# A change to a kernel

A Trainium2 kernel in Tile for eight cores. Each change is traced through the code before it is run; then its result is given, and at the end why.

## The inputs

From the reference program:

~~~python
kernel_name = 'mk_metaformer_d1_conv_nchw512_r4_9ae4a3'
~~~

The reference program's inputs, by name, type and shape, before any split over the cores:

~~~text
x: bfloat16 [16, 128, 48, 48]
L0_conv_norm_w: bfloat16 [128]
L0_conv_norm_b: bfloat16 [128]
L0_conv_fc1_w: bfloat16 [128, 8]
L0_conv_fc1_b: bfloat16 [8]
L0_conv_fc2_w: bfloat16 [8, 128]
L0_conv_fc2_b: bfloat16 [128]
L0_conv_Win: bfloat16 [4, 32, 64]
L0_conv_conv_w: bfloat16 [4, 32, 1, 3, 3]
L0_conv_conv_b: bfloat16 [4, 32]
L0_conv_Wx: bfloat16 [4, 10, 32]
L0_conv_Wdt: bfloat16 [4, 32, 8]
L0_conv_dt_bias: bfloat16 [4, 32]
L0_conv_A_log: bfloat16 [4, 32, 1]
L0_conv_Dp: bfloat16 [4, 32]
L0_conv_onorm_w: bfloat16 [4, 32]
L0_conv_onorm_b: bfloat16 [4, 32]
L0_conv_Wout: bfloat16 [4, 32, 32]
L0_conv_proj_w: bfloat16 [128, 128]
L0_conv_proj_b: bfloat16 [128]
L0_conv_skip_scale: bfloat16 [1]
L0_ffn_gate_weight: bfloat16 [128, 16]
L0_ffn_w1: bfloat16 [16, 128, 128]
L0_ffn_b1: bfloat16 [16, 128]
L0_ffn_w2: bfloat16 [16, 128, 128]
L0_ffn_b2: bfloat16 [16, 128]
~~~

## The kernel

This version passes the check below.

~~~python
import numpy as np
import ml_dtypes
from concourse import mybir, bass
BF = mybir.dt.bfloat16
H = mybir.dt.float16
F32 = mybir.dt.float32
I32 = mybir.dt.int32
AF = mybir.ActivationFunctionType
ALU = mybir.AluOpType
AX = mybir.AxisListType
W = 48
S = 2304
NT = 18
NE = 16
TOPK = 288
ROUNDS = 10
def input_shard_spec():
    return {"x": (("core_a", "core_b", "hbm"), None, None, None)}
def kernel(tc, ins, outs):
    nc = tc.nc
    out = outs[0]
    v, sc, gp, pe, sy = nc.vector, nc.scalar, nc.gpsimd, nc.tensor, nc.sync
    bf = ml_dtypes.bfloat16
    eye = np.eye(128, dtype=np.float32)
    blk = np.kron(np.eye(4, dtype=np.float32), np.ones((32, 32), np.float32))
    cmats = np.concatenate(
        [
            eye,
            eye - 1.0 / 128,
            eye - blk / 32,
            blk,
            np.ones((128, 128), np.float32),
            np.full((128, 1), 1.0 / 128, np.float32),
            np.kron(np.eye(4, dtype=np.float32), np.full((32, 1), 1.0 / 32, np.float32)),
        ],
        axis=1,
    ).astype(bf)
    cdram = nc.inline_tensor(cmats, name="cmats")
    steps_np = np.zeros((128, ROUNDS, 3, NE), np.float32)
    for r in range(ROUNDS):
        for j in range(3):
            steps_np[:, r, j, :] = (j + 1) * 4.0 ** -(r + 1)
    sdram = nc.inline_tensor(steps_np.reshape(128, -1), name="steps")
    from contextlib import ExitStack
    with ExitStack() as es:
        cp = es.enter_context(tc.sbuf_pool(name="consts", bufs=1))
        wp = es.enter_context(tc.sbuf_pool(name="work", bufs=1))
        pp = es.enter_context(tc.psum_pool(name="ps", bufs=3))
        pa = es.enter_context(tc.psum_pool(name="acc", bufs=2))
        def ps_tile():
            return pp.tile([128, 2, 512], F32, name="ps", tag="ps")
        def acc_tile():
            return pa.tile([128, 512], F32, name="acc", tag="acc")
        xb = []
        for b in range(2):
            t = cp.tile([128, S], BF, name=f"x{b}")
            sy.dma_start(t[:], ins["x"][b].rearrange("c h w -> c (h w)"))
            xb.append(t)
        cm = cp.tile([128, cmats.shape[1]], BF, name="cm")
        sc.dma_start(cm[:], cdram[:])
        ident = cm[:, 0:128]
        cen = cm[:, 128:256]
        gcen = cm[:, 256:384]
        bmask = cm[:, 384:512]
        ones = cm[:, 512:640]
        r128 = cm[:, 640:641]
        r32 = cm[:, 641:645]
        stp = cp.tile([128, ROUNDS, 3, NE], F32, name="stp")
        sy.dma_start(stp[:].rearrange("p r j e -> p (r j e)"), sdram[:])
        NV = 9
        names = [
            ("L0_conv_norm_w", None),
            ("L0_conv_norm_b", None),
            ("L0_conv_conv_b", "k d -> (k d)"),
            ("L0_conv_dt_bias", "k d -> (k d)"),
            ("L0_conv_A_log", "k d n -> (k d n)"),
            ("L0_conv_Dp", "k d -> (k d)"),
            ("L0_conv_onorm_w", "k d -> (k d)"),
            ("L0_conv_onorm_b", "k d -> (k d)"),
            ("L0_conv_proj_b", None),
            ("L0_conv_fc2_b", None),
        ]
        NR = len(names)
        rows = cp.tile([NR + NE, 128], BF, name="rows")
        for i, (n, pat) in enumerate(names):
            src = ins[n][:]
            if pat:
                src = src.rearrange(pat)
            (sy if i % 2 else sc).dma_start(rows[i : i + 1, :], src.unsqueeze(0))
        sy.dma_start(rows[NR : NR + NE, :], ins["L0_ffn_b1"][:])
        rps = pp.tile([128, 32], BF, name="rps", tag="ps")
        pe.transpose(rps[:, 0 : NR + NE], rows[:], ident[0 : NR + NE, 0 : NR + NE])
        vec = cp.tile([128, NR + NE], F32, name="vec")
        v.tensor_copy(vec[:], rps[:, 0 : NR + NE])
        col = lambda i: vec[:, i : i + 1]
        nw, nb, cb, dtb, alog, dpv, onw, onb, pb, f2b = [col(i) for i in range(NR)]
        b1 = [col(NR + e) for e in range(NE)]
        nega = cp.tile([128, 1], F32, name="nega")
        sc.activation(nega[:], alog, AF.Exp)
        v.tensor_scalar(nega[:], nega[:], -1.0, None, ALU.mult)
        wink = cp.tile([128, 64], BF, name="wink")
        sy.dma_start(wink[:], ins["L0_conv_Win"][:].rearrange("k d e -> (k d) e"))
        cwb = cp.tile([128, 288], BF, name="cwb")
        for k in range(4):
            (sy if k % 2 else sc).dma_start(
                cwb[32 * k : 32 * k + 32, :],
                ins["L0_conv_conv_w"][k].rearrange("d o a b -> (d o a b)").partition_broadcast(32),
            )
        wcv = cp.tile([128, 4, 9, 32], H, name="wcv")
        gp.memset(wcv[:], 0.0)
        for k in range(4):
            s = slice(32 * k, 32 * k + 32)
            v.tensor_tensor(
                wcv[s, k],
                wink[s, 0:32].unsqueeze(1).broadcast_to([32, 9, 32]),
                cwb[s].rearrange("p (d t) -> p t d", t=9),
                ALU.mult,
            )
        bexp = lambda ap: ap.unsqueeze(1).broadcast_to([128, 4, 32])
        m4 = lambda ap: ap.rearrange("p (k d) -> p k d", k=4)
        wz = cp.tile([128, 128], H, name="wz")
        v.tensor_tensor(m4(wz[:]), bexp(wink[:, 32:64]), m4(bmask), ALU.mult)
        wok = cp.tile([128, 32], BF, name="wok")
        sy.dma_start(wok[:], ins["L0_conv_Wout"][:].rearrange("k d e -> (k d) e"))
        wo = cp.tile([128, 128], H, name="wo")
        v.tensor_tensor(m4(wo[:]), bexp(wok[:]), m4(bmask), ALU.mult)
        wxr = cp.tile([32, 128], BF, name="wxr")
        gp.memset(wxr[:], 0.0)
        wdtT = cp.tile([32, 32], BF, name="wdtT")
        wxT = cp.tile([128, 2], F32, name="wxT")
        wxTb = cp.tile([128, 2], BF, name="wxTb")
        for k in range(4):
            (sy if k % 2 else sc).dma_start(wxr[8 * k : 8 * k + 8, 32 * k : 32 * k + 32], ins["L0_conv_Wx"][k, 0:8, :])
            (sc if k % 2 else sy).dma_start(wdtT[8 * k : 8 * k + 8, :], ins["L0_conv_Wdt"][k].rearrange("d r -> r d"))
            (sy if k % 2 else sc).dma_start(wxTb[32 * k : 32 * k + 32, :], ins["L0_conv_Wx"][k, 8:10, :].rearrange("r d -> d r"))
        v.tensor_copy(wxT[:], wxTb[:])
        dps = ps_tile()
        pe.matmul(dps[:, 0, 0:32], wxr[:], wdtT[:], start=True, stop=True)
        wd = cp.tile([128, 128], H, name="wd")
        v.tensor_tensor(m4(wd[:]), bexp(dps[:, 0, 0:32]), m4(bmask), ALU.mult)
        wB = cp.tile([128, 128], H, name="wB")
        v.tensor_scalar(wB[:], bmask, wxT[:, 0:1], None, ALU.mult)
        wC = cp.tile([128, 128], H, name="wC")
        v.tensor_scalar(wC[:], bmask, wxT[:, 1:2], None, ALU.mult)
        gcd = cp.tile([128, 128], H, name="gcd")
        v.tensor_scalar(gcd[:], gcen, dpv, None, ALU.mult)
        pwr = cp.tile([128, 128], BF, name="pwr")
        sy.dma_start(pwr[:], ins["L0_conv_proj_w"][:])
        pw = cp.tile([128, 128], H, name="pw")
        v.tensor_scalar(pw[:], pwr[:], nw, None, ALU.mult)
        pwm = cp.tile([128, 1], F32, name="pwm")
        v.tensor_reduce(pwm[:], pw[:], AX.X, ALU.add)
        v.tensor_scalar(pwm[:], pwm[:], 1.0 / 128, None, ALU.mult)
        pwc = cp.tile([128, 128], H, name="pwc")
        v.tensor_scalar(pwc[:], pw[:], pwm[:], None, ALU.subtract)
        nbb = cp.tile([128, 1], BF, name="nbb")
        v.tensor_copy(nbb[:], nb)
        bps = ps_tile()
        pe.matmul(bps[:, 0, 0:1], pwr[:], nbb[:], start=True, stop=True)
        bias = cp.tile([128, 1], F32, name="bias")
        v.tensor_tensor(bias[:], bps[:, 0, 0:1], pb, ALU.add)
        biasb = cp.tile([128, 1], BF, name="biasb")
        v.tensor_copy(biasb[:], bias[:])
        bps2 = ps_tile()
        pe.matmul(bps2[:, 0, 0:1], cen, biasb[:], start=True, stop=True)
        biasc = cp.tile([128, 1], F32, name="biasc")
        v.tensor_copy(biasc[:], bps2[:, 0, 0:1])
        fc1 = cp.tile([128, 8], BF, name="fc1")
        sy.dma_start(fc1[:], ins["L0_conv_fc1_w"][:])
        fc2 = cp.tile([8, 128], BF, name="fc2")
        sy.dma_start(fc2[:], ins["L0_conv_fc2_w"][:])
        f1bb = cp.tile([8, 1], BF, name="f1bb")
        sy.dma_start(f1bb[:], ins["L0_conv_fc1_b"][:].unsqueeze(1))
        f1b = cp.tile([8, 1], F32, name="f1b")
        v.tensor_copy(f1b[:], f1bb[:])
        f2h = cp.tile([128, 1], F32, name="f2h")
        v.tensor_scalar(f2h[:], f2b, 0.5, None, ALU.mult)
        skb = cp.tile([128, 1], BF, name="skb")
        sy.dma_start(skb[:], ins["L0_conv_skip_scale"][:].partition_broadcast(128))
        skh = cp.tile([128, 1], F32, name="skh")
        v.tensor_scalar(skh[:], skb[:], 0.5, None, ALU.mult)
        gw = cp.tile([128, NE], BF, name="gw")
        sy.dma_start(gw[:], ins["L0_ffn_gate_weight"][:])
        w1 = cp.tile([128, NE, 128], BF, name="w1")
        sy.dma_start(w1[:], ins["L0_ffn_w1"][:].rearrange("e d f -> d e f"))
        w2 = cp.tile([128, NE, 128], BF, name="w2")
        sc.dma_start(w2[:], ins["L0_ffn_w2"][:].rearrange("e f d -> f e d"))
        b2 = cp.tile([NE, 128], BF, name="b2")
        sy.dma_start(b2[:], ins["L0_ffn_b2"][:])
        def rsqrt_small(tag, vps, n, scale, eps, split):
            a = wp.tile([128, n], F32, name="rv", tag="rv" + tag, bufs=2)
            v.tensor_scalar(a[:], vps, scale, eps, ALU.mult, ALU.add)
            y = wp.tile([128, n], F32, name="ry", tag="ry" + tag, bufs=2)
            v.tensor_scalar(y[:].bitcast(I32), a[:].bitcast(I32), 1, None, ALU.logical_shift_right)
            v.tensor_scalar(y[:].bitcast(I32), y[:].bitcast(I32), -1.0, 1597463007.0, ALU.mult, ALU.add)
            t = wp.tile([128, n], F32, name="rt", tag="rt" + tag, bufs=2)
            r = wp.tile([128, n], BF if split else H, name="rr", tag="rr" + tag, bufs=2)
            for it in range(3):
                v.tensor_tensor(t[:], y[:], y[:], ALU.mult)
                v.scalar_tensor_tensor(t[:], t[:], -0.5, a[:], ALU.mult, ALU.mult)
                v.scalar_tensor_tensor(r[:] if it == 2 and not split else y[:], t[:], 1.5, y[:], ALU.add, ALU.mult)
            if not split:
                return [r]
            v.tensor_copy(r[:], y[:])
            rl = wp.tile([128, n], BF, name="rl", tag="rl" + tag, bufs=2)
            v.tensor_tensor(rl[:], y[:], r[:], ALU.subtract)
            return [r, rl]
        def p2(ps):
            return ps[:, :, 0:384]
        def s2(ap, c):
            return ap[:, 768 * c : 768 * c + 768].rearrange("p (j n) -> p j n", j=2)
        def layer_norm(tag, b, fill, evac_bias, scale, eps, groups, apply, first=False):
            xc = wp.tile([128, S], F32 if first else H, name="xc", tag="da" if first else "xc", bufs=1)
            sq = wp.tile([128, S], BF, name="sq", tag="sq", bufs=1)
            vps = acc_tile()
            for c in range(3):
                ps = ps_tile()
                fill(ps, c)
                if evac_bias is None:
                    sc.activation(s2(xc[:], c), p2(ps), AF.Copy)
                else:
                    sc.activation(s2(xc[:], c), p2(ps), AF.Identity, bias=evac_bias)
                sl = slice(768 * c, 768 * c + 768)
                v.tensor_tensor(sq[:, sl], xc[:, sl], xc[:, sl], ALU.mult)
                rhs = r128 if groups == 1 else r32
                for i in range(6 * c, 6 * c + 6):
                    pe.matmul(vps[:, groups * i : groups * i + groups], sq[:, 128 * i : 128 * i + 128], rhs, start=True, stop=True)
            r = rsqrt_small(tag, vps[:, 0 : NT * groups], NT * groups, scale, eps, first)
            for c in range(3):
                ps = ps_tile()
                for i in range(6):
                    t = 6 * c + i
                    dst = slice(128 * (i % 3), 128 * (i % 3) + 128)
                    if groups == 1:
                        for ri, rr in enumerate(r):
                            pe.matmul(
                                ps[:, i // 3, dst],
                                rr[:, t : t + 1].broadcast_to([128, 128]),
                                ident,
                                start=ri == 0,
                                stop=ri == len(r) - 1,
                            )
                    else:
                        for k in range(4):
                            pe.matmul(
                                ps[32 * k : 32 * k + 32, i // 3, dst],
                                r[0][:, 4 * t + k : 4 * t + k + 1].broadcast_to([128, 32]),
                                ident,
                                start=True,
                                stop=True,
                                tile_position=(0, 32 * k),
                            )
                apply(c, s2(xc[:], c), ps)
        every = []
        for b in range(2):
            every.append(nc.dram_tensor(f"every{b}", [8, 128, S], BF))
        def front(b):
            x = xb[b]
            xw = wp.tile([128, S], H, name="xw", tag="xw", bufs=1)
            xp = wp.tile([128, 50, 52], H, name="xp", tag="xp", bufs=2)
            gp.memset(xp[:], 0.0)
            zs = wp.tile([128, 3], F32, name="zs", tag="zs", bufs=2)
            def fill1(ps, c):
                for j in range(2):
                    o = 768 * c + 384 * j
                    pe.matmul(ps[:, j, 0:384], cen, x[:, o : o + 384], start=True, stop=True)
            def apply1(c, xc, ps):
                v.scalar_tensor_tensor(
                    s2(xw[:], c), xc, nw, p2(ps), ALU.mult, ALU.mult, accum_out=zs[:, c : c + 1]
                )
                gp.tensor_scalar(
                    xp[:, 1 + 16 * c : 17 + 16 * c, 2:50],
                    xw[:, 768 * c : 768 * c + 768].rearrange("p (h w) -> p h w", w=W),
                    1.0,
                    nb,
                    ALU.mult,
                    ALU.add,
                )
            layer_norm("a", b, fill1, None, 1.0 + 1e-5, 1e-11, 1, apply1, first=True)
            zm = wp.tile([128, 1], F32, name="zm", tag="zm", bufs=2)
            v.tensor_reduce(zm[:], zs[:], AX.X, ALU.add)
            zb = wp.tile([128, 1], BF, name="zb", tag="zb", bufs=2)
            v.tensor_scalar(zb[:], zm[:], 1.0 / S, nb, ALU.mult, ALU.add)
            a1 = acc_tile()
            pe.matmul(a1[0:8, 0:1], fc1[:], zb[:], start=True, stop=True)
            h1 = wp.tile([8, 1], BF, name="h1", tag="h1", bufs=2)
            sc.activation(h1[:], a1[0:8, 0:1], AF.Relu, bias=f1b[:])
            a2 = acc_tile()
            pe.matmul(a2[:, 0:1], fc2[:], h1[:], start=True, stop=True)
            se = wp.tile([128, 1], F32, name="se", tag="se", bufs=2)
            sc.activation(se[:], a2[:, 0:1], AF.Tanh, bias=f2h[:], scale=0.5)
            v.scalar_tensor_tensor(se[:], se[:], 1.0, skh[:], ALU.add, ALU.mult)
            def win(k, q, dy, dx):
                p0 = dx + 1
                if k == 0:
                    return xp[:, 8 * q + dy : 8 * q + dy + 8, p0 : p0 + 48]
                if k == 1:
                    return xp[:, 40 - 8 * q + dy : 48 - 8 * q + dy, p0 : p0 + 48][:, ::-1, ::-1]
                xt = xp[:].rearrange("p h w -> p w h")
                if k == 2:
                    return xt[:, p0 + 8 * q : p0 + 8 * q + 8, dy : dy + 48]
                return xt[:, p0 + 40 - 8 * q : p0 + 48 - 8 * q, dy : dy + 48][:, ::-1, ::-1]
            u = wp.tile([128, S], H, name="u", tag="u", bufs=1)
            sz = wp.tile([128, S], H, name="sz", tag="sz", bufs=1)
            for c in range(3):
                ps = ps_tile()
                for j in range(2):
                    q = 2 * c + j
                    for t in range(9):
                        for k in range(4):
                            pe.matmul(
                                ps[32 * k : 32 * k + 32, j, 0:384],
                                wcv[:, k, t, :],
                                win(k, q, t // 3, t % 3),
                                start=t == 0,
                                stop=t == 8,
                                tile_position=(0, 32 * k),
                            )
                sc.activation(s2(u[:], c), p2(ps), AF.Silu, bias=cb)
            for c in range(3):
                ps = ps_tile()
                for j in range(2):
                    q = 2 * c + j
                    for k in range(4):
                        pe.matmul(
                            ps[32 * k : 32 * k + 32, j, 0:384],
                            wz[:, 32 * k : 32 * k + 32],
                            win(k, q, 1, 1),
                            start=True,
                            stop=True,
                            tile_position=(0, 32 * k),
                        )
                sc.activation(s2(sz[:], c), p2(ps), AF.Silu)
            de = wp.tile([128, S], BF, name="de", tag="de", bufs=1)
            du = wp.tile([128, S], BF, name="du", tag="du", bufs=1)
            for c in range(3):
                ps = ps_tile()
                for j in range(2):
                    pe.matmul(ps[:, j, 0:384], wd[:], u[:, 768 * c + 384 * j : 768 * c + 384 * j + 384], start=True, stop=True)
                sc.activation(s2(de[:], c), p2(ps), AF.Softplus, bias=dtb)
                sl = slice(768 * c, 768 * c + 768)
                gp.tensor_tensor(du[:, sl], de[:, sl], u[:, sl], ALU.mult)
            da = wp.tile([128, S], F32, name="da", tag="da", bufs=1)
            sc.activation(da[:], de[:], AF.Exp, scale=nega[:])
            db = wp.tile([128, S], BF, name="db", tag="db", bufs=1)
            hs = wp.tile([128, S], H, name="hs", tag="de", bufs=1)
            hst = wp.tile([128, 3], F32, name="hst", tag="hst", bufs=2)
            hc = wp.tile([128, S], H, name="hc", tag="xw", bufs=1)
            for c in range(3):
                sl = slice(768 * c, 768 * c + 768)
                ps = ps_tile()
                for j in range(2):
                    pe.matmul(ps[:, j, 0:384], wB[:], u[:, 768 * c + 384 * j : 768 * c + 384 * j + 384], start=True, stop=True)
                v.tensor_tensor(s2(db[:], c), s2(du[:], c), p2(ps), ALU.mult)
                v.tensor_tensor_scan(
                    hs[:, sl], da[:, sl], db[:, sl], 0.0 if c == 0 else hs[:, 768 * c - 1 : 768 * c], ALU.mult, ALU.add
                )
                ps = ps_tile()
                for j in range(2):
                    pe.matmul(ps[:, j, 0:384], wC[:], u[:, 768 * c + 384 * j : 768 * c + 384 * j + 384], start=True, stop=True)
                v.tensor_tensor(s2(hc[:], c), s2(hs[:], c), p2(ps), ALU.mult)
            def fill2(ps, c):
                for j in range(2):
                    o = 768 * c + 384 * j
                    pe.matmul(ps[:, j, 0:384], gcen, hc[:, o : o + 384], start=True, stop=False)
                    pe.matmul(ps[:, j, 0:384], gcd[:], u[:, o : o + 384], start=False, stop=True)
            g = wp.tile([128, S], H, name="g", tag="du", bufs=1)
            def apply2(c, xc, ps):
                sl = slice(768 * c, 768 * c + 768)
                v.scalar_tensor_tensor(s2(g[:], c), xc, onw, p2(ps), ALU.mult, ALU.mult)
                v.scalar_tensor_tensor(g[:, sl], g[:, sl], onb, sz[:, sl], ALU.add, ALU.mult)
            layer_norm("b", b, fill2, None, 1.0, 1e-5, 4, apply2)
            def gwin(k, q):
                if k == 0:
                    return g[:, 384 * q : 384 * q + 384]
                if k == 1:
                    return g[:, S - 384 * q - 384 : S - 384 * q][:, ::-1]
                gt = g[:].rearrange("p (j i) -> p i j", i=48)
                if k == 2:
                    return gt[:, 8 * q : 8 * q + 8, :]
                return gt[:, 40 - 8 * q : 48 - 8 * q, :][:, ::-1, ::-1]
            xm = wp.tile([128, S], H, name="xm", tag="xw", bufs=1)
            for c in range(3):
                ps = ps_tile()
                for j in range(2):
                    q = 2 * c + j
                    for k in range(4):
                        pe.matmul(
                            ps[32 * k : 32 * k + 32, j, 0:384],
                            wo[:, 32 * k : 32 * k + 32],
                            gwin(k, q),
                            start=True,
                            stop=True,
                            tile_position=(0, 32 * k),
                        )
                for j in range(2):
                    q = 2 * c + j
                    v.scalar_tensor_tensor(
                        xm[:, 384 * q : 384 * q + 384].rearrange("p (h w) -> p h w", w=W),
                        ps[:, j, 0:384].rearrange("p (h w) -> p h w", w=W),
                        se[:],
                        xp[:, 1 + 8 * q : 9 + 8 * q, 2:50],
                        ALU.mult,
                        ALU.mult,
                    )
            def fill3(ps, c):
                for j in range(2):
                    o = 768 * c + 384 * j
                    pe.matmul(ps[:, j, 0:384], cen, xm[:, o : o + 384], start=True, stop=True)
            xn = wp.tile([128, S], H, name="xn", tag="xn", bufs=2)
            def apply3(c, xc, ps):
                v.tensor_tensor(s2(xn[:], c), xc, p2(ps), ALU.mult)
            layer_norm("a", b, fill3, None, 1.0, 1e-5, 1, apply3)
            def fill4(ps, c):
                for j in range(2):
                    o = 768 * c + 384 * j
                    pe.matmul(ps[:, j, 0:384], pwc[:], xn[:, o : o + 384], start=True, stop=False)
                    pe.matmul(ps[:, j, 0:384], cen, x[:, o : o + 384], start=False, stop=True)
            xl = wp.tile([128, S], H, name="xl", tag="xl", bufs=1)
            def apply4(c, xc, ps):
                v.tensor_tensor(s2(xl[:], c), xc, p2(ps), ALU.mult)
            layer_norm("a", b, fill4, biasc[:], 1.0, 1e-5, 1, apply4)
            return xn, xl
        def moe(b, xn, xl):
            x = xb[b]
            lg = acc_tile()
            for i in range(NT):
                pe.matmul(lg[:, NE * i : NE * i + NE], xl[:, 128 * i : 128 * i + 128], gw[:], start=True, stop=True)
            t3 = lambda ap: ap.rearrange("p (t e) -> p t e", e=NE)
            mx = wp.tile([128, NT], F32, name="mx", tag="mx", bufs=2)
            v.tensor_reduce(mx[:], t3(lg[:, 0 : NT * NE]), AX.X, ALU.max)
            af = wp.tile([128, NT * NE], F32, name="af", tag="af", bufs=2)
            v.tensor_tensor(t3(af[:]), t3(lg[:, 0 : NT * NE]), mx[:].unsqueeze(2).broadcast_to([128, NT, NE]), ALU.subtract)
            sc.activation(af[:], af[:], AF.Exp)
            sm = wp.tile([128, NT], F32, name="sm", tag="sm", bufs=2)
            v.tensor_reduce(sm[:], t3(af[:]), AX.X, ALU.add)
            v.reciprocal(sm[:], sm[:])
            v.tensor_tensor(t3(af[:]), t3(af[:]), sm[:].unsqueeze(2).broadcast_to([128, NT, NE]), ALU.mult)
            lo = wp.tile([128, NE], F32, name="lo", tag="lo", bufs=2)
            v.memset(lo[:], 0.0)
            b3 = lambda ap: ap.unsqueeze(1).broadcast_to([128, 3, NE])
            for r in range(ROUNDS):
                th = wp.tile([128, 3, NE], F32, name="th", tag="th", bufs=2)
                v.tensor_tensor(th[:], stp[:, r], b3(lo[:]), ALU.add)
                mk = wp.tile([128, 3, NT, NE], BF, name="mk", tag="mk", bufs=2)
                v.tensor_tensor(
                    mk[:],
                    t3(af[:]).unsqueeze(1).broadcast_to([128, 3, NT, NE]),
                    th[:].unsqueeze(2).broadcast_to([128, 3, NT, NE]),
                    ALU.is_ge,
                )
                cn = acc_tile()
                for i in range(NT):
                    pe.matmul(cn[:, 0:48].rearrange("p (j e) -> p j e", j=3), ones, mk[:, :, i, :], start=i == 0, stop=i == NT - 1)
                ge = wp.tile([128, 3, NE], F32, name="ge", tag="ge", bufs=2)
                v.tensor_scalar(
                    ge[:].rearrange("p j e -> p (j e)"), cn[:, 0:48], TOPK - 0.5, 4.0 ** -(r + 1), ALU.is_ge, ALU.mult
                )
                dl = wp.tile([128, NE], F32, name="dl", tag="dl", bufs=2)
                v.tensor_reduce(dl[:], ge[:].rearrange("p j e -> p e j"), AX.X, ALU.add)
                v.tensor_tensor(lo[:], lo[:], dl[:], ALU.add)
            mk2 = wp.tile([128, NT * NE], F32, name="mk2", tag="mk2", bufs=1)
            v.tensor_tensor(t3(mk2[:]), t3(af[:]), lo[:].unsqueeze(1).broadcast_to([128, NT, NE]), ALU.is_ge)
            gm = wp.tile([128, NT * NE], BF, name="gm", tag="gm", bufs=2)
            v.tensor_tensor(gm[:], mk2[:], af[:], ALU.mult)
            gT = wp.tile([NE, S], BF, name="gT", tag="gT", bufs=2)
            for c in range(3):
                gps = pp.tile([128, 768], BF, name="gps", tag="ps")
                for i in range(6):
                    t = 6 * c + i
                    pe.transpose(gps[0:NE, 128 * i : 128 * i + 128], gm[:, NE * t : NE * t + NE], ident)
                v.tensor_copy(gT[:, 768 * c : 768 * c + 768], gps[0:NE, :])
            gd = nc.dram_tensor(f"gd{b}", [NE, S], BF)
            sy.dma_start(gd[:], gT[:])
            hs = []
            for e in range(NE):
                h = wp.tile([128, S], BF, name="h", tag="h", bufs=16)
                for c in range(3):
                    ps = ps_tile()
                    for j in range(2):
                        o = 768 * c + 384 * j
                        pe.matmul(ps[:, j, 0:384], w1[:, e, :], xl[:, o : o + 384], start=True, stop=True)
                    sc.activation(s2(h[:], c), p2(ps), AF.Gelu_apprx_tanh, bias=b1[e])
                hs.append(h)
            for e in range(NE):
                gb = wp.tile([128, S], BF, name="gb", tag="gb", bufs=3)
                sy.dma_start(gb[:], gd[e].partition_broadcast(128))
                v.tensor_tensor(hs[e][:], hs[e][:], gb[:], ALU.mult)
            ob = wp.tile([128, S], BF, name="ob", tag="xw", bufs=1)
            for q in range(6):
                sl = slice(384 * q, 384 * q + 384)
                acc = acc_tile()
                pe.matmul(acc[:, 0:384], pw[:], xn[:, sl], start=True, stop=False)
                pe.matmul(acc[:, 0:384], ident, x[:, sl], start=False, stop=False)
                pe.matmul(acc[:, 0:384], b2[:], gT[:, sl], start=False, stop=False)
                for e in range(NE):
                    pe.matmul(acc[:, 0:384], w2[:, e, :], hs[e][:, sl], start=False, stop=e == NE - 1)
                v.tensor_scalar(ob[:, sl], acc[:, 0:384], bias[:], None, ALU.add)
            with tc.collective(replica_groups=[list(range(8))], shared_outs=[every[b][:]], sems=1) as cc:
                (recv,) = cc.sems
                inc = cc.remote_dma_broadcast_einops(every[b][:], ob[:], remote_sem=recv, repeat="R p f -> S R p f")
                cc.wait_inc(recv, inc, acquire=[every[b][:]])
            sy.dma_start(
                out.rearrange("(r b) c h w -> b r c (h w)", b=2)[b],
                every[b][:],
            )
        pass
        for b in range(2):
            moe(b, *front(b))
~~~

## The check

Each version is built for the chip and then run in the instruction-level simulator with its race detector on. The run must end, and the outputs must be finite and agree with the reference within bounds. A version can fail by a data race, a semaphore race, a deadlock, NaN or inf, wrong values, a read of memory that it has not written, or a refusal by the build. The simulator fills memory that was never written with NaN and refuses most reads of bytes that still belong to an earlier tile. Tile gives a tile its slot at its first write; tiles of one tag take their slots in the order in which the code first writes them, while other ready work may be reordered; a deadlock over slots is found when the kernel is built.

## Change 1, to the kernel above

~~~diff
--- before.py
+++ after.py
@@ -14,6 +14,7 @@
 NE = 16
 TOPK = 288
 ROUNDS = 10
+NM = 28
 def input_shard_spec():
     return {"x": (("core_a", "core_b", "hbm"), None, None, None)}
 def kernel(tc, ins, outs):
@@ -36,11 +37,10 @@
         axis=1,
     ).astype(bf)
     cdram = nc.inline_tensor(cmats, name="cmats")
-    steps_np = np.zeros((128, ROUNDS, 3, NE), np.float32)
-    for r in range(ROUNDS):
-        for j in range(3):
-            steps_np[:, r, j, :] = (j + 1) * 4.0 ** -(r + 1)
-    sdram = nc.inline_tensor(steps_np.reshape(128, -1), name="steps")
+    offs = [np.repeat(np.arange(1, 4, dtype=np.float64) * 4.0 ** -(r + 1), NE) for r in range(ROUNDS)]
+    dlt = [offs[0]] + [offs[r + 1] - offs[r] for r in range(ROUNDS - 1)] + [-offs[-1]]
+    steps_np = np.broadcast_to(np.concatenate(dlt)[None, :], (128, (ROUNDS + 1) * 48)).astype(bf)
+    sdram = nc.inline_tensor(np.ascontiguousarray(steps_np), name="steps")
     from contextlib import ExitStack
     with ExitStack() as es:
         cp = es.enter_context(tc.sbuf_pool(name="consts", bufs=1))
@@ -65,8 +65,10 @@
         ones = cm[:, 512:640]
         r128 = cm[:, 640:641]
         r32 = cm[:, 641:645]
-        stp = cp.tile([128, ROUNDS, 3, NE], F32, name="stp")
-        sy.dma_start(stp[:].rearrange("p r j e -> p (r j e)"), sdram[:])
+        stp = cp.tile([128, ROUNDS + 1, 48], BF, name="stp")
+        sy.dma_start(stp[:].rearrange("p r n -> p (r n)"), sdram[:])
+        o128 = cp.tile([128, 128], BF, name="o128")
+        gp.memset(o128[:], 1.0 / 128)
         NV = 9
         names = [
             ("L0_conv_norm_w", None),
@@ -148,11 +150,15 @@
         sy.dma_start(pwr[:], ins["L0_conv_proj_w"][:])
         pw = cp.tile([128, 128], H, name="pw")
         v.tensor_scalar(pw[:], pwr[:], nw, None, ALU.mult)
+        pwf = cp.tile([128, 128], H, name="pwf")
+        cps = ps_tile()
+        pe.matmul(cps[:, 0, 0:128], cen, pw[:], start=True, stop=True)
+        v.tensor_copy(pwf[:], cps[:, 0, 0:128])
         pwm = cp.tile([128, 1], F32, name="pwm")
-        v.tensor_reduce(pwm[:], pw[:], AX.X, ALU.add)
+        v.tensor_reduce(pwm[:], cps[:, 0, 0:128], AX.X, ALU.add)
         v.tensor_scalar(pwm[:], pwm[:], 1.0 / 128, None, ALU.mult)
         pwc = cp.tile([128, 128], H, name="pwc")
-        v.tensor_scalar(pwc[:], pw[:], pwm[:], None, ALU.subtract)
+        v.tensor_scalar(pwc[:], cps[:, 0, 0:128], pwm[:], None, ALU.subtract)
         nbb = cp.tile([128, 1], BF, name="nbb")
         v.tensor_copy(nbb[:], nb)
         bps = ps_tile()
@@ -194,11 +200,11 @@
             v.tensor_scalar(y[:].bitcast(I32), a[:].bitcast(I32), 1, None, ALU.logical_shift_right)
             v.tensor_scalar(y[:].bitcast(I32), y[:].bitcast(I32), -1.0, 1597463007.0, ALU.mult, ALU.add)
             t = wp.tile([128, n], F32, name="rt", tag="rt" + tag, bufs=2)
-            r = wp.tile([128, n], BF if split else H, name="rr", tag="rr" + tag, bufs=2)
-            for it in range(3):
+            r = wp.tile([128, n], BF if split else H, name="rr", tag="rr" + tag + str(split), bufs=2)
+            for it in range(2):
                 v.tensor_tensor(t[:], y[:], y[:], ALU.mult)
                 v.scalar_tensor_tensor(t[:], t[:], -0.5, a[:], ALU.mult, ALU.mult)
-                v.scalar_tensor_tensor(r[:] if it == 2 and not split else y[:], t[:], 1.5, y[:], ALU.add, ALU.mult)
+                v.scalar_tensor_tensor(r[:] if it == 1 and not split else y[:], t[:], 1.5, y[:], ALU.add, ALU.mult)
             if not split:
                 return [r]
             v.tensor_copy(r[:], y[:])
@@ -209,23 +215,32 @@
             return ps[:, :, 0:384]
         def s2(ap, c):
             return ap[:, 768 * c : 768 * c + 768].rearrange("p (j n) -> p j n", j=2)
-        def layer_norm(tag, b, fill, evac_bias, scale, eps, groups, apply, first=False):
-            xc = wp.tile([128, S], F32 if first else H, name="xc", tag="da" if first else "xc", bufs=1)
-            sq = wp.tile([128, S], BF, name="sq", tag="sq", bufs=1)
+        def layer_norm(tag, fill, evac_bias, scale, eps, groups, apply, mode, src=None):
+            first = mode == "first"
+            xc = None
+            if mode != "direct":
+                xc = wp.tile([128, S], F32 if first else H, name="xc", tag="da" if first else "m", bufs=2 if first else NM)
+            sq = wp.tile([128, S], BF, name="sq", tag="m", bufs=NM)
             vps = acc_tile()
             for c in range(3):
                 ps = ps_tile()
                 fill(ps, c)
-                if evac_bias is None:
-                    sc.activation(s2(xc[:], c), p2(ps), AF.Copy)
+                sl = slice(768 * c, 768 * c + 768)
+                if mode != "direct":
+                    if evac_bias is None:
+                        sc.activation(s2(xc[:], c), p2(ps), AF.Copy)
+                    else:
+                        sc.activation(s2(xc[:], c), p2(ps), AF.Identity, bias=evac_bias)
+                if mode == "evac":
+                    v.tensor_tensor(sq[:, sl], xc[:, sl], xc[:, sl], ALU.mult)
                 else:
-                    sc.activation(s2(xc[:], c), p2(ps), AF.Identity, bias=evac_bias)
-                sl = slice(768 * c, 768 * c + 768)
-                v.tensor_tensor(sq[:, sl], xc[:, sl], xc[:, sl], ALU.mult)
+                    sc.activation(s2(sq[:], c), p2(ps), AF.Square)
                 rhs = r128 if groups == 1 else r32
                 for i in range(6 * c, 6 * c + 6):
                     pe.matmul(vps[:, groups * i : groups * i + groups], sq[:, 128 * i : 128 * i + 128], rhs, start=True, stop=True)
+                yield
             r = rsqrt_small(tag, vps[:, 0 : NT * groups], NT * groups, scale, eps, first)
+            yield
             for c in range(3):
                 ps = ps_tile()
                 for i in range(6):
@@ -250,13 +265,14 @@
                                 stop=True,
                                 tile_position=(0, 32 * k),
                             )
-                apply(c, s2(xc[:], c), ps)
+                apply(c, s2((src if src is not None else xc)[:], c), ps)
+                yield
         every = []
         for b in range(2):
-            every.append(nc.dram_tensor(f"every{b}", [8, 128, S], BF))
+            every.append([nc.dram_tensor(f"every{b}{hf}", [8, 128, S // 2], BF) for hf in range(2)])
         def front(b):
             x = xb[b]
-            xw = wp.tile([128, S], H, name="xw", tag="xw", bufs=1)
+            xw = wp.tile([128, S], H, name="xw", tag="m", bufs=NM)
             xp = wp.tile([128, 50, 52], H, name="xp", tag="xp", bufs=2)
             gp.memset(xp[:], 0.0)
             zs = wp.tile([128, 3], F32, name="zs", tag="zs", bufs=2)
@@ -276,7 +292,7 @@
                     ALU.mult,
                     ALU.add,
                 )
-            layer_norm("a", b, fill1, None, 1.0 + 1e-5, 1e-11, 1, apply1, first=True)
+            yield from layer_norm("a", fill1, None, 1.0 + 1e-5, 1e-11, 1, apply1, "first")
             zm = wp.tile([128, 1], F32, name="zm", tag="zm", bufs=2)
             v.tensor_reduce(zm[:], zs[:], AX.X, ALU.add)
             zb = wp.tile([128, 1], BF, name="zb", tag="zb", bufs=2)
@@ -300,8 +316,8 @@
                 if k == 2:
                     return xt[:, p0 + 8 * q : p0 + 8 * q + 8, dy : dy + 48]
                 return xt[:, p0 + 40 - 8 * q : p0 + 48 - 8 * q, dy : dy + 48][:, ::-1, ::-1]
-            u = wp.tile([128, S], H, name="u", tag="u", bufs=1)
-            sz = wp.tile([128, S], H, name="sz", tag="sz", bufs=1)
+            u = wp.tile([128, S], H, name="u", tag="m", bufs=NM)
+            sz = wp.tile([128, S], H, name="sz", tag="m", bufs=NM)
             for c in range(3):
                 ps = ps_tile()
                 for j in range(2):
@@ -317,6 +333,7 @@
                                 tile_position=(0, 32 * k),
                             )
                 sc.activation(s2(u[:], c), p2(ps), AF.Silu, bias=cb)
+                yield
             for c in range(3):
                 ps = ps_tile()
                 for j in range(2):
@@ -331,8 +348,9 @@
                             tile_position=(0, 32 * k),
                         )
                 sc.activation(s2(sz[:], c), p2(ps), AF.Silu)
-            de = wp.tile([128, S], BF, name="de", tag="de", bufs=1)
-            du = wp.tile([128, S], BF, name="du", tag="du", bufs=1)
+                yield
+            de = wp.tile([128, S], BF, name="de", tag="m", bufs=NM)
+            du = wp.tile([128, S], BF, name="du", tag="m", bufs=NM)
             for c in range(3):
                 ps = ps_tile()
                 for j in range(2):
@@ -340,12 +358,15 @@
                 sc.activation(s2(de[:], c), p2(ps), AF.Softplus, bias=dtb)
                 sl = slice(768 * c, 768 * c + 768)
                 gp.tensor_tensor(du[:, sl], de[:, sl], u[:, sl], ALU.mult)
-            da = wp.tile([128, S], F32, name="da", tag="da", bufs=1)
-            sc.activation(da[:], de[:], AF.Exp, scale=nega[:])
-            db = wp.tile([128, S], BF, name="db", tag="db", bufs=1)
-            hs = wp.tile([128, S], H, name="hs", tag="de", bufs=1)
+                yield
+            da = wp.tile([128, S], F32, name="da", tag="da", bufs=2)
+            for c in range(3):
+                sl = slice(768 * c, 768 * c + 768)
+                sc.activation(da[:, sl], de[:, sl], AF.Exp, scale=nega[:])
+            db = wp.tile([128, S], BF, name="db", tag="m", bufs=NM)
+            hs = wp.tile([128, S], H, name="hs", tag="m", bufs=NM)
             hst = wp.tile([128, 3], F32, name="hst", tag="hst", bufs=2)
-            hc = wp.tile([128, S], H, name="hc", tag="xw", bufs=1)
+            hc = wp.tile([128, S], H, name="hc", tag="m", bufs=NM)
             for c in range(3):
                 sl = slice(768 * c, 768 * c + 768)
                 ps = ps_tile()
@@ -359,17 +380,19 @@
                 for j in range(2):
                     pe.matmul(ps[:, j, 0:384], wC[:], u[:, 768 * c + 384 * j : 768 * c + 384 * j + 384], start=True, stop=True)
                 v.tensor_tensor(s2(hc[:], c), s2(hs[:], c), p2(ps), ALU.mult)
+                yield
             def fill2(ps, c):
                 for j in range(2):
                     o = 768 * c + 384 * j
                     pe.matmul(ps[:, j, 0:384], gcen, hc[:, o : o + 384], start=True, stop=False)
                     pe.matmul(ps[:, j, 0:384], gcd[:], u[:, o : o + 384], start=False, stop=True)
-            g = wp.tile([128, S], H, name="g", tag="du", bufs=1)
+            g = wp.tile([128, S], H, name="g", tag="m", bufs=NM)
             def apply2(c, xc, ps):
                 sl = slice(768 * c, 768 * c + 768)
                 v.scalar_tensor_tensor(s2(g[:], c), xc, onw, p2(ps), ALU.mult, ALU.mult)
-                v.scalar_tensor_tensor(g[:, sl], g[:, sl], onb, sz[:, sl], ALU.add, ALU.mult)
-            layer_norm("b", b, fill2, None, 1.0, 1e-5, 4, apply2)
+                v.tensor_scalar(g[:, sl], g[:, sl], onb, None, ALU.add)
+                v.tensor_tensor(g[:, sl], g[:, sl], sz[:, sl], ALU.mult)
+            yield from layer_norm("b", fill2, None, 1.0, 1e-5, 4, apply2, "evac")
             def gwin(k, q):
                 if k == 0:
                     return g[:, 384 * q : 384 * q + 384]
@@ -379,7 +402,7 @@
                 if k == 2:
                     return gt[:, 8 * q : 8 * q + 8, :]
                 return gt[:, 40 - 8 * q : 48 - 8 * q, :][:, ::-1, ::-1]
-            xm = wp.tile([128, S], H, name="xm", tag="xw", bufs=1)
+            xm = wp.tile([128, S], H, name="xm", tag="m", bufs=NM)
             for c in range(3):
                 ps = ps_tile()
                 for j in range(2):
@@ -403,26 +426,29 @@
                         ALU.mult,
                         ALU.mult,
                     )
+                yield
             def fill3(ps, c):
                 for j in range(2):
                     o = 768 * c + 384 * j
                     pe.matmul(ps[:, j, 0:384], cen, xm[:, o : o + 384], start=True, stop=True)
-            xn = wp.tile([128, S], H, name="xn", tag="xn", bufs=2)
+            xn = wp.tile([128, S], H, name="xn", tag="m", bufs=NM)
             def apply3(c, xc, ps):
                 v.tensor_tensor(s2(xn[:], c), xc, p2(ps), ALU.mult)
-            layer_norm("a", b, fill3, None, 1.0, 1e-5, 1, apply3)
+            yield from layer_norm("a", fill3, None, 1.0, 1e-5, 1, apply3, "direct", src=xm)
             def fill4(ps, c):
                 for j in range(2):
                     o = 768 * c + 384 * j
                     pe.matmul(ps[:, j, 0:384], pwc[:], xn[:, o : o + 384], start=True, stop=False)
                     pe.matmul(ps[:, j, 0:384], cen, x[:, o : o + 384], start=False, stop=True)
-            xl = wp.tile([128, S], H, name="xl", tag="xl", bufs=1)
+            xl = wp.tile([128, S], H, name="xl", tag="m", bufs=NM)
             def apply4(c, xc, ps):
                 v.tensor_tensor(s2(xl[:], c), xc, p2(ps), ALU.mult)
-            layer_norm("a", b, fill4, biasc[:], 1.0, 1e-5, 1, apply4)
-            return xn, xl
-        def moe(b, xn, xl):
-            x = xb[b]
+            yield from layer_norm("a", fill4, biasc[:], 1.0, 1e-5, 1, apply4, "evac")
+            res[b] = (xn, xl)
+        gts = {}
+        hts = {}
+        def topk(b):
+            xn, xl = res[b]
             lg = acc_tile()
             for i in range(NT):
                 pe.matmul(lg[:, NE * i : NE * i + NE], xl[:, 128 * i : 128 * i + 128], gw[:], start=True, stop=True)
@@ -436,74 +462,126 @@
             v.tensor_reduce(sm[:], t3(af[:]), AX.X, ALU.add)
             v.reciprocal(sm[:], sm[:])
             v.tensor_tensor(t3(af[:]), t3(af[:]), sm[:].unsqueeze(2).broadcast_to([128, NT, NE]), ALU.mult)
-            lo = wp.tile([128, NE], F32, name="lo", tag="lo", bufs=2)
-            v.memset(lo[:], 0.0)
-            b3 = lambda ap: ap.unsqueeze(1).broadcast_to([128, 3, NE])
+            yield
+            th = pa.tile([128, 512], F32, name="th", tag="acc")
+            pe.matmul(th[:, 0:48], o128[:], stp[:, 0, :], start=True, stop=True)
+            th3 = th[:, 0:48].rearrange("p (j e) -> p j e", j=3)
             for r in range(ROUNDS):
-                th = wp.tile([128, 3, NE], F32, name="th", tag="th", bufs=2)
-                v.tensor_tensor(th[:], stp[:, r], b3(lo[:]), ALU.add)
                 mk = wp.tile([128, 3, NT, NE], BF, name="mk", tag="mk", bufs=2)
                 v.tensor_tensor(
                     mk[:],
                     t3(af[:]).unsqueeze(1).broadcast_to([128, 3, NT, NE]),
-                    th[:].unsqueeze(2).broadcast_to([128, 3, NT, NE]),
+                    th3.unsqueeze(2).broadcast_to([128, 3, NT, NE]),
                     ALU.is_ge,
                 )
                 cn = acc_tile()
                 for i in range(NT):
                     pe.matmul(cn[:, 0:48].rearrange("p (j e) -> p j e", j=3), ones, mk[:, :, i, :], start=i == 0, stop=i == NT - 1)
-                ge = wp.tile([128, 3, NE], F32, name="ge", tag="ge", bufs=2)
+                ge = wp.tile([128, 3, NE], BF, name="ge", tag="ge", bufs=2)
                 v.tensor_scalar(
                     ge[:].rearrange("p j e -> p (j e)"), cn[:, 0:48], TOPK - 0.5, 4.0 ** -(r + 1), ALU.is_ge, ALU.mult
                 )
-                dl = wp.tile([128, NE], F32, name="dl", tag="dl", bufs=2)
-                v.tensor_reduce(dl[:], ge[:].rearrange("p j e -> p e j"), AX.X, ALU.add)
-                v.tensor_tensor(lo[:], lo[:], dl[:], ALU.add)
+                pe.matmul(th[:, 0:48], o128[:], stp[:, r + 1, :], start=False, stop=True, skip_group_check=True)
+                for j in range(3):
+                    pe.matmul(
+                        th3,
+                        o128[:],
+                        ge[:, j, :].unsqueeze(1).broadcast_to([128, 3, NE]),
+                        start=False,
+                        stop=True,
+                        skip_group_check=True,
+                    )
+                yield
             mk2 = wp.tile([128, NT * NE], F32, name="mk2", tag="mk2", bufs=1)
-            v.tensor_tensor(t3(mk2[:]), t3(af[:]), lo[:].unsqueeze(1).broadcast_to([128, NT, NE]), ALU.is_ge)
+            v.tensor_tensor(t3(mk2[:]), t3(af[:]), th[:, 0:NE].unsqueeze(1).broadcast_to([128, NT, NE]), ALU.is_ge)
             gm = wp.tile([128, NT * NE], BF, name="gm", tag="gm", bufs=2)
             v.tensor_tensor(gm[:], mk2[:], af[:], ALU.mult)
             gT = wp.tile([NE, S], BF, name="gT", tag="gT", bufs=2)
             for c in range(3):
-                gps = pp.tile([128, 768], BF, name="gps", tag="ps")
+                gps = pa.tile([128, 768], BF, name="gps", tag="acc")
                 for i in range(6):
                     t = 6 * c + i
                     pe.transpose(gps[0:NE, 128 * i : 128 * i + 128], gm[:, NE * t : NE * t + NE], ident)
                 v.tensor_copy(gT[:, 768 * c : 768 * c + 768], gps[0:NE, :])
             gd = nc.dram_tensor(f"gd{b}", [NE, S], BF)
             sy.dma_start(gd[:], gT[:])
-            hs = []
+            gts[b] = (gT, gd)
+            yield
+        def gelu(b):
+            xn, xl = res[b]
+            hts[b] = []
             for e in range(NE):
-                h = wp.tile([128, S], BF, name="h", tag="h", bufs=16)
+                h = wp.tile([128, S], BF, name="h", tag="m", bufs=NM)
+                hts[b].append(h)
                 for c in range(3):
                     ps = ps_tile()
                     for j in range(2):
                         o = 768 * c + 384 * j
                         pe.matmul(ps[:, j, 0:384], w1[:, e, :], xl[:, o : o + 384], start=True, stop=True)
                     sc.activation(s2(h[:], c), p2(ps), AF.Gelu_apprx_tanh, bias=b1[e])
-                hs.append(h)
-            for e in range(NE):
-                gb = wp.tile([128, S], BF, name="gb", tag="gb", bufs=3)
-                sy.dma_start(gb[:], gd[e].partition_broadcast(128))
-                v.tensor_tensor(hs[e][:], hs[e][:], gb[:], ALU.mult)
-            ob = wp.tile([128, S], BF, name="ob", tag="xw", bufs=1)
-            for q in range(6):
-                sl = slice(384 * q, 384 * q + 384)
-                acc = acc_tile()
-                pe.matmul(acc[:, 0:384], pw[:], xn[:, sl], start=True, stop=False)
-                pe.matmul(acc[:, 0:384], ident, x[:, sl], start=False, stop=False)
-                pe.matmul(acc[:, 0:384], b2[:], gT[:, sl], start=False, stop=False)
-                for e in range(NE):
-                    pe.matmul(acc[:, 0:384], w2[:, e, :], hs[e][:, sl], start=False, stop=e == NE - 1)
-                v.tensor_scalar(ob[:, sl], acc[:, 0:384], bias[:], None, ALU.add)
-            with tc.collective(replica_groups=[list(range(8))], shared_outs=[every[b][:]], sems=1) as cc:
-                (recv,) = cc.sems
-                inc = cc.remote_dma_broadcast_einops(every[b][:], ob[:], remote_sem=recv, repeat="R p f -> S R p f")
-                cc.wait_inc(recv, inc, acquire=[every[b][:]])
-            sy.dma_start(
-                out.rearrange("(r b) c h w -> b r c (h w)", b=2)[b],
-                every[b][:],
-            )
-        pass
-        for b in range(2):
-            moe(b, *front(b))
+                    yield
+        def combine(b):
+            xn, xl = res[b]
+            gT, gd = gts[b]
+            x = xb[b]
+            for hf in range(2):
+                ss = slice(1152 * hf, 1152 * hf + 1152)
+                for e4 in range(4):
+                    gb = wp.tile([128, 4, 1152], BF, name="gb", tag="gb", bufs=2)
+                    sy.dma_start(gb[:], gd[4 * e4 : 4 * e4 + 4, ss].partition_broadcast(128))
+                    for ei in range(4):
+                        h = hts[b][4 * e4 + ei]
+                        (gp if ei == 3 else v).tensor_tensor(h[:, ss], h[:, ss], gb[:, ei, :], ALU.mult)
+                        if ei % 2:
+                            yield
+                ob = wp.tile([128, 1152], BF, name="ob", tag="ob", bufs=2)
+                for q in range(3):
+                    sl = slice(1152 * hf + 384 * q, 1152 * hf + 384 * q + 384)
+                    acc = acc_tile()
+                    pe.matmul(acc[:, 0:384], pwf[:], xn[:, sl], start=True, stop=False)
+                    pe.matmul(acc[:, 0:384], ident, x[:, sl], start=False, stop=False)
+                    pe.matmul(acc[:, 0:384], b2[:], gT[:, sl], start=False, stop=False)
+                    for e in range(NE):
+                        pe.matmul(acc[:, 0:384], w2[:, e, :], hts[b][e][:, sl], start=False, stop=e == NE - 1)
+                    sc.activation(ob[:, 384 * q : 384 * q + 384], acc[:, 0:384], AF.Identity, bias=bias[:])
+                    yield
+                ev = every[b][hf]
+                with tc.collective(replica_groups=[list(range(8))], shared_outs=[ev[:]], sems=1) as cc:
+                    (recv,) = cc.sems
+                    inc = cc.remote_dma_broadcast_einops(ev[:], ob[:], remote_sem=recv, repeat="R p f -> S R p f")
+                    cc.wait_inc(recv, inc, acquire=[ev[:]])
+                (sc if hf else sy).dma_start(
+                    out.rearrange("(r b) c h w -> b r c (h w)", b=2)[b][:, :, ss],
+                    ev[:],
+                )
+                yield
+        res = {}
+        def take(g, n=1):
+            for _ in range(n):
+                if next(g, "end") == "end":
+                    return False
+            return True
+        A, B = front(0), front(1)
+        take(A, 7)
+        live = True
+        while take(A):
+            take(B)
+        T0, G0 = topk(0), gelu(0)
+        while take(T0):
+            take(G0, 1)
+            take(B, 2)
+        while take(B):
+            take(G0, 1)
+        C0 = combine(0)
+        T1, G1 = topk(1), gelu(1)
+        while take(T1):
+            take(G0, 2)
+        while take(G0):
+            pass
+        while take(C0):
+            take(G1, 1)
+        while take(G1):
+            pass
+        C1 = combine(1)
+        while take(C1):
+            pass
~~~

### Trace

1. Hunks in order.
- `NM = 28` sizes a new shared tag "m".
- `steps_np` becomes bf16 threshold differences, 11 x 48; `stp` is [128, 11, 48] BF, and `o128` holds 1/128.
- `pwf` is `pw` centred by the PE; `pwm` and `pwc` now read `cps` in PSUM.
- The rsqrt does 2 Newton steps, and its `rr` tag is split by `split`.
- `layer_norm` becomes a generator with modes; `xc` and `sq` go to "m", and "da" has 2 buffers.
- `every` is split into halves.
- `front` becomes a generator, with xw, u, sz, de, du, db, hs, hc, g, xm, xn and xl in "m".
- `apply2` splits one vector instruction in two.
- `topk` keeps `th` in PSUM tag "acc"; `gps` moves to "acc".
- `gelu` puts `h` in "m".
- `combine` works by halves, with "gb" of [128, 4, 1152] x 2 and "ob" of [128, 1152] x 2.
- A driver interleaves the generators.

2. Threshold numbers. Is bf16 enough? `offs[r+1] - offs[r]` is j·(4^-(r+2) − 4^-(r+1)) = −3j·4^-(r+2), with j in 1 to 3, so 3, 6 or 9 times a power of two. That is exact in bf16. The matmul with `o128` averages 128 equal rows, which is exact in fp32. `ge` holds 4^-(r+1) or 0, and the three `ge[:, j, :]` matmuls add its sum to every j. After round 9, `stp[:, 10]` is −offs[9], so `th[:, 0:NE]` equals the old `lo`.

3. `th` accumulation. The first matmul has `start=True` and the later ones `start=False`. Does `cn` with `start=True` clear the bits of `th`? `th` and `cn` are separate tiles in "acc", one bank each, and the Trainium skill's PSUM page limits the zero region to the bank containing the output. The bits of `th` stay set, so the adds accumulate. The read in `mk` takes `af` from SBUF and only `th3` from PSUM, so it has one PSUM tensor input.

4. Centring moved into weights. `cps` = cen.T @ pw centres over input channels. In "direct" mode `apply3` multiplies the uncentred `xm` by the rstd, and `sq` is the square of the centred PSUM values. The centred weight `pwf` therefore removes the mean. `pwc` subtracts the row mean of `cps`, which centres the output as well. `combine` uses `pwf` with `xn`. The values agree.

5. PSUM slots. ps: 3 x 2 banks; acc: 2 x 1 bank; 8 in all. `gps` is 768 x 2 = 1536 bytes and fits one bank. Can "acc" deadlock?
- `front` has 43 yields. A takes 7, then 36 more with B beside it, so B has 7 left: its last layer_norm.
- In the T0 loop, trip 1 writes `lg`, then B's `vps` for c = 0 and 1. Trip 2 writes `th` and wants a slot for `cn`, so `cn` waits for `vps`.
- `vps` is finished by B's c = 2 and its rsqrt. These need "ps" and "ra"-style tiles, nothing from `cn`. Other ready work may go ahead, so the slot comes back.
- In the remaining rounds `th` keeps one slot and the successive `cn` tiles use the other.
- In T1, B is finished. A's and B's `vps` overlap at most two at a time, for example A steps 30 to 33 against B steps 23 to 26.

No cycle appears.

6. "m" slots. After B: xn0, 16 h0, xn1 and xl1 make 19 once xl0 is released. C0 has 24 yields, so G1 gets 24 steps, or 8 `h` tiles, making 27 of 28. Later `h` tiles come after all of C0 in the code, and C0 needs no "m" tile. No cycle appears here either.

7. Space is where the growth is large, so the bytes per partition are added up.
- Tag "m": S x 2 = 4608 bytes, x 28 = 129024.
- "da": 2304 x 4 = 9216, x 2 = 18432. Running 147456.
- "xp": 50 x 52 x 2 = 5200, x 2 = 10400. Running 157856.
- "gT": 4608 x 2 = 9216. Running 167072.
- "gb": 4 x 1152 x 2 = 9216, x 2 = 18432. Running 185504.
- "ob": 2304 x 2 = 4608. Running 190112.
- "mk": 3 x 18 x 16 x 2 = 1728, x 2 = 3456. Running 193568.
- "af" 2304, "mk2" 1152, "gm" 1152. Running 198176.
- The rsqrt tiles, group "b" (72 columns) and group "a" (18 columns), about 2800; statistics tiles under 1100. Running about 202000.

8. The constants, same unit. x0 and x1 take 9216; w1 and w2 8192; `wcv` 2304; `cm` 1290; `stp` 1056; `cwb` 576. Ten 128 x 128 two-byte matrices (wz, wo, wd, wB, wC, gcd, pwr, pw, pwf, pwc) take 2560. `o128`, `rows`, `wxr`, `fc2` and `b2` take 1280. The small vectors take about 800. Sum: about 27300. Together with step 7 this is about 229300 bytes.

9. Is that under the limit? The Trainium skill's SBUF page gives 224 KiB active and about 208 KiB usable on trn2 after the DMA-descriptor scratch: 212992 bytes. The total exceeds it by about 16 KB, far more than any rounding in the small tiles.
- Without any of the roughly 4 KB of small work tiles, or the small vectors, it still exceeds 212992.
- The two pools `cp` and `wp` are entered in one `ExitStack` and live together, so no bytes are shared between them. Within `wp`, each tag owns its `bufs` slots.
- A control on the count: the earlier kernel had 16 x 4608 for `h`, 3 x 4608 for `gb`, 2 x 4608 for `gT`, 11 x 4608 for the two-byte work tiles, 9216 for `da` and 10400 for `xp`. That is 167072, plus about 11000 small and about 29000 of constants (its `stp` was 1920), so about 207000. That lies below 212992, which agrees with its passing.
- The new one adds about 22 KB: the "m" family went from 27 slots to 28, `da` added 9216, `gb` 4608 and `ob` 4608.

The suspicion stands: the pools do not fit.

10. Remaining places, briefly.
- `gp.tensor_tensor` in `combine` has SBUF operands only.
- `rr` has a tag per dtype.
- `ev` is written per half, and its wait acquires the same tensor.
- `res`, `gts` and `hts` are filled before use: A ends before `topk(0)`, T0 before C0, and G0 before C0.
- `ob` is [128, 1152], matching each half of `every`.

11. Weighing. The dataflow, the threshold arithmetic and the slot order hold. The sum in step 9 fails on every schedule and is met at allocation, before anything runs. The forecast is that the build refuses for lack of SBUF space. The remaining doubt is whether the allocator's limit is the 208 KiB named there.

Verdict before the run: the build refuses it (chance of passing: 7 in 100).

### Result

The version was refused by the build.

~~~text
ValueError: Not enough space for pool "work" with 197.4375 kb per partition, max_allocated=0 in MemoryType.SB. There was 181.125 kb per partition left
Pool allocated at kernel.py:54
~~~

## Trying a fix

Step 9 found this fault: "work" asks for 197.4375 kb with 181.125 kb left, 16.3125 kb too many. Each "m" slot costs 4.5 kb, so `NM = 24` frees 18 kb. The driver must then start at most five `h` tiles of `G1` beside `C0`, over the 19 held.

~~~diff
--- before.py
+++ after.py
@@ -15,5 +15,5 @@
 TOPK = 288
 ROUNDS = 10
-NM = 28
+NM = 24
 def input_shard_spec():
     return {"x": (("core_a", "core_b", "hbm"), None, None, None)}
@@ -579,6 +579,8 @@
         while take(G0):
             pass
+        n = 0
         while take(C0):
-            take(G1, 1)
+            take(G1, 1 if n % 8 < 5 else 0)
+            n += 1
         while take(G1):
             pass
~~~

The pool falls to 179.4375 kb, below 181.125 kb. In code order "m" holds 20 tiles when `gelu(0)` ends, and 19 + 5 = 24 during `C0`, because 15 steps of `G1` write five tiles; the two fronts together hold fewer. No slot cycle is expected. What remains is a fault that the refusal hid, such as `cn` waiting for `vps` in "acc", or a numerical one from the two-step rsqrt. Chance of passing: 77 in 100.

The patched version passed the check.

The run confirms that the pool now fits and that 24 "m" slots build without deadlock; the patched version was not run on a chip. The patch cures the fault. It gives up four slots and moves nine `G1` steps behind `C0`. "must then start at most five" is unproven: `C0` needs no "m" tile, and no run tested that hunk alone. One buffer each for "gb" and "da" would free 18432 bytes instead, which no run tested.

## Why change 1 failed

The deciding rule is the message's: a pool must fit in the space left, whatever the schedule. `cp` and `wp` live together in one `ExitStack`, and each tag of `wp` reserves its `bufs` slots for the whole kernel. Before the change, one "da" buffer, the smaller "gb" and an output tile that shared tag "xw" kept the sum below the limit.

On a chip. The build refuses this version, so no program exists and nothing reaches a chip.

The trace in hindsight. The forecast was right. Step 7, with steps 8 and 9, decided it: "about 202000" for the work pool against 202176, and constants of "about 27300" against the 27520 that a 208 KiB limit implies. Step 9's control has two wrong parts that nearly cancel: "about 11000 small" is about 12700, and "about 29000 of constants" is about 27700, so the total becomes about 207500 instead of about 207000, still below 212992, and the control's conclusion stands. Step 5's example "A steps 30 to 33 against B steps 23 to 26" is misplaced: B's `vps` is last read in step 23, so the two overlap only at A's step 30; A 37 to 40 against B 30 to 33 is the real overlap. Its limit of two holds, and the patched version met no deadlock in "acc". The message settles the doubt over the limit left in step 11.

To carry over. When a change adds or enlarges tiles or tags, or raises a `bufs`, sum tile bytes times `bufs` over every tag of the pools that live together, and compare with the roughly 208 KiB per partition that the SBUF page gives as usable.
